# A change to a kernel

A Trainium2 kernel in raw Bass. Each change is traced through the code before it is run; then its result is given, and at the end why.

## The inputs

From the reference program:

~~~python
kernel_name = 'mk_audio_tower_d1_tok_audfeat1024_r4_b6c59b'
~~~

The reference program's inputs, by name, type and shape:

~~~text
x: float32 [8, 750, 256]
L0_attn_bind_key: float32 [256]
L0_attn_unbind_key: float32 [256]
L0_attn_gate: float32 [1]
L0_attn_decay: float32 []
L0_ffn_integration_weight: float32 [256]
L0_ffn_mu: float32 [256]
L0_ffn_router_w1: float32 [256, 64]
L0_ffn_router_b1: float32 [64]
L0_ffn_router_w2: float32 [64, 8]
L0_ffn_router_b2: float32 [8]
L0_ffn_halt_w1: float32 [256, 64]
L0_ffn_halt_b1: float32 [64]
L0_ffn_halt_w2: float32 [64, 1]
L0_ffn_halt_b2: float32 [1]
L0_ffn_expert_w1: float32 [8, 512, 64]
L0_ffn_expert_b1: float32 [8, 64]
L0_ffn_expert_w2: float32 [8, 64, 768]
L0_ffn_expert_b2: float32 [8, 768]
L0_ffn_shared_w1: float32 [512, 64]
L0_ffn_shared_b1: float32 [64]
L0_ffn_shared_w2: float32 [64, 768]
L0_ffn_shared_b2: float32 [768]
L0_ffn_shared_weight: float32 []
L0_ffn_refine_w1: float32 [256, 512]
L0_ffn_refine_b1: float32 [512]
L0_ffn_refine_w2: float32 [512, 256]
L0_ffn_refine_b2: float32 [256]
~~~

## The kernel

This version passes the check below. Parts that the changes do not touch are left out, as marked.

~~~python
import concourse.bass as bass
from concourse import mybir
from contextlib import ExitStack
P = 128
BATCH, SEQ, D = 8, 750, 256
SEG, DIL = 256, 2
NS = -(-SEQ // SEG)
NT = BATCH * NS
TAIL = (SEQ - (NS - 1) * SEG + DIL - 1) // DIL
E, HID, REF = 8, 64, 512
KD = D // P
EC = E * HID // P
PC = EC - 1
ORDER = [1, 2, 3, 4, 5, 6, 0, 7]
REP, NREP = 36, 4
MR = (NREP - 1) * REP + E
BR = 3
NX = 2 * NS
LATE = NT - 3
LN_EPS = 1e-5
_KEPT = [[("ident", P)],
         [("part", 3), ("decay", 1), ("gate", 1), ("sw", 1), ("b1r", 1),
# ... lines 23 to 26 left out
_STAGED = [[("bind", KD * D), ("unbind", KD * D)],
# ... lines 28 to 32 left out
_ALL = sum(_KEPT + _STAGED, [])
def _columns(groups):
    return sum(n for group in groups for _, n in group)
def _offsets():
    at, out = 0, {}
    for name, n in _ALL:
        out[name] = (at, n)
        at += n
    return out
OFF = _offsets()
NKEPT, NSTAGED = _columns(_KEPT), _columns(_STAGED)
TAN, RB = BR * BR * D, BR * D
NWORK = NS * (TAN + RB) + 3 * BR * D + 2 * D
class Tile:
    def __init__(self, b, s, low=None):
        self.b, self.s = b, s
        self.n = b * NS + s
        self.low = self.n if low is None else low
        self.x, self.turn = self.n % NX, self.n // NX
    def at(self, k):
        q, s = divmod(self.s + k, NS)
        return Tile(self.b + q, s, self.low + k)
    def exists(self):
        return not isinstance(self.n, int) or 0 <= self.n < NT
    def newest(self):
        return self.n == NT - 1
def passed(eng, sem, tile, back=0, per=1, step=None):
    step = per if step is None else step
    if tile.low - back < 0:
        assert isinstance(tile.n, int)
        return
    eng.wait_ge(sem, (tile.n - back) * per + step)
PARTS = [slice(0, 2), slice(2, EC)]
ENDS = [slice(0, HID), slice(HID, P)]
def audio_layer(nc, x, turned_x, params, out):
    fp32, f32r, bf16 = mybir.dt.float32, mybir.dt.float32r, mybir.dt.bfloat16
    u32 = mybir.dt.uint32
    ALU, ACT, AX = mybir.AluOpType, mybir.ActivationFunctionType, mybir.AxisListType
    ctx = ExitStack()
    with ctx:
        def sb(name, shape, dt=fp32):
            return ctx.enter_context(nc.sbuf_tensor(name, shape, dt))
        def ps(name, cols):
            return ctx.enter_context(nc.psum_tensor(name, [P, cols], fp32))
        def sem(name):
            return ctx.enter_context(nc.semaphore(name))
        par = sb("par", [P, NKEPT])
        work = sb("work", [P, NWORK])
        def pv(name, rows=P):
            a, n = OFF[name]
            return par[0:rows, a:a + n]
        def staged(name, rows=P):
            a, n = OFF[name]
            return work[0:rows, a - NKEPT:a - NKEPT + n]
# ... lines 87 to 93 left out
        w1r = pv("w1r").rearrange("p (k c m) -> p k c m", k=KD, c=1)
# ... lines 95 to 97 left out
        SK = HID + 2
# ... lines 99 to 146 left out
        xfT = sb("xfT", [P, KD, P])
        xj = [sb(f"xj_{w}", [P, KD, 2, P], f32r) for w in ("hi", "lo")]
        rh = sb("rh", [HID, P])
        lg = sb("lg", [P, E])
# ... lines 151 to 176 left out
        both = sb("both", [P, 2, D])
        x2 = sb("x2", [P, D])
        x2T = sb("x2T", [P, KD, P])
        rg = sb("rg", [P, REF // P, P])
        rgp = [sb(f"rg_{w}", [P, REF // P, P], f32r) for w in ("hi", "lo")]
        y = [sb(f"y{s}", [P, D]) for s in range(NS)]
        ctl = [ps("ctl0", 1024), ps("ctl1", 1024)]
        pa = ps("pa", 512)
        pb = ps("pb", 512)
        cd = ps("cd", 1024)
        pc, pd = cd[:, 0:512], cd[:, 512:1024]
        def refine_ps(o):
            return ctl[1][:, 512:1024] if o.low < LATE else pd
        def refined(o):
            return ctl[0][:, 3 * D:4 * D] if o.low < LATE else pa[:, 0:D]
# ... lines 192 to 214 left out
        vpe1_g, rs1_g, hx_g, vpe2_g, rs2_g, u0_g, bs_g, base_g, hl1_g, hl2_g, u1_g, rgl_g, x1l_g, xfl_g = (
            sem(n) for n in "vpe1_g rs1_g hx_g vpe2_g rs2_g u0_g bs_g base_g hl1_g hl2_g u1_g rgl_g x1l_g xfl_g".split())
        block = ctx.enter_context(nc.Block())
        def sides(n, f):
            return slice(0 if n else 1, 2 if f else 1)
        def pairs(tile, j, c):
            return mexp[tile.s][:, :, :].rearrange("p (c j) m -> p j c m", j=2)[:, j, c, :]
        def run(slot):
            for t in range(-3, NT + 3):
                slot(Tile(t // NS, t % NS))
        @block.sync
        def _(sp):
            def load(groups, i, dst, first, done, rows=P):
                a = _columns(groups[0:i])
                z = a + _columns(groups[i:i + 1])
                sp.dma_start(dst[0:rows, a:z], params[0:rows, first + a:first + z]).then_inc(done[i], 16)
            def staging(i, rows=P):
                load(_STAGED, i, work, NKEPT, stage_in, rows)
            def keeping(i):
                load(_KEPT, i, par, 0, par_in)
            def tile_in(tile):
                rows = TAIL if tile.s == NS - 1 else P
                src = x_pairs[bass.ds(tile.b * (SEQ // DIL) + tile.s * P, rows), 0:D]
                sp.dma_start(xa[tile.x][0:rows, :], src).then_inc(x_in[tile.x], 16)
            def turned_in(tile):
                sp.dma_start(xT[tile.s][:, :, :].rearrange("p k m -> p (k m)"),
                             turned_x[bass.ds(tile.n * P, P), :]).then_inc(xT_in[tile.s], 16)
# ... lines 242 to 259 left out
            def slot(t):
                z, o = t.at(4), t.at(-3)
                if z.exists() and z.low > 2:
                    passed(sp, att_ps, z, back=NX)
                    tile_in(z)
                    passed(sp, score_ps, z, back=NS)
                    turned_in(z)
                if o.exists():
                    passed(sp, y_v, o)
                    sp.dma_start(out[bass.ds(o.n * P, P), :], y[o.s][:, :]).then_inc(y_out[o.s], 16)
# ... lines 270 to 273 left out
        def _(pool):
            TT = nc.gpsimd.tensor_tensor
# ... lines 276 to 278 left out
            pool.wait_ge(par_in[1], 16)
            TT(ib[:, :], pv("iw"), pv("rb2"), ALU.mult).then_inc(set_pool, 1)
            pool.wait_ge(set_pool, 2)
            def mask_lo(tile, j, part, done, gl_v, read, back):
                passed(pool, gl_v, tile)
                passed(pool, read, tile, back=back, per=BR, step=j + 2)
                for i, c in enumerate([slice(0, 2), slice(2, PC)] if j == 0 else [slice(0, PC)]):
                    passed(pool, me_sb, tile, per=2, step=i + j + 1)
                    TT(hm[1][:, j, c, :], gl[:, c, part, :], pairs(tile, j, c), ALU.mult).then_inc(done, 1)
            def refine_lo(o):
                passed(pool, rgh_sb, o)
                passed(pool, rl2_ps, o, back=1)
                TT(rgp[1][:, :, :], rg[:, :, :], rgp[0][:, :, :].bitcast(fp32), ALU.subtract).then_inc(rgl_g, 1)
            def state_lo(tile, part, src, hi_sb, done, joint):
                passed(pool, hi_sb, tile)
                passed(pool, e_ps, joint, back=1, per=2)
                TT(xj[1][:, :, part, :], src[:, 0:KD, :], xj[0][:, :, part, :].bitcast(fp32),
                   ALU.subtract).then_inc(done, 1)
            def slot(t):
                e, f, n, m, o = t.at(2), t.at(1), t.at(-1), t.at(-2), t.at(-3)
                if f.exists():
                    passed(pool, xn_v, f)
                    passed(pool, mv2_v, f, back=1)
                    TT(hx[:, :], h[:, :], xn[:, :], ALU.add).then_inc(hx_g, 1)
                if t.exists():
                    for j in range(2):
                        mask_lo(t, j, 1, hl1_g, gl1_v, *((u2_ps, 2) if m.exists() else (u1_ps, 1)))
                if f.exists():
                    passed(pool, mv2_v, f)
                    TT(vpe2[:, :], mv2[:, 1:2], eps_t[:, :], ALU.add).then_inc(vpe2_g, 1)
                    passed(pool, vpe2_g, f)
                    TT(rs2[:, :], vpe2[:, :], mhalf_t[:, :], ALU.pow).then_inc(rs2_g, 1)
# ... lines 311 to 316 left out
                if f.exists():
                    passed(pool, mask_v, f)
                    passed(pool, y_v, f, back=NX)
                    TT(base[f.x][:, :], h2[:, :], xf[f.s][:, :], ALU.add).then_inc(bs_g, 1)
                    passed(pool, bs_g, f)
                    TT(base[f.x][:, :], base[f.x][:, :], ib[:, :], ALU.add).then_inc(base_g, 1)
                    passed(pool, x1_v, f, back=NS)
                    TT(u0[f.s][:, :], xf[f.s][:, :], pv("mu"), ALU.subtract).then_inc(u0_g, 1)
                if n.exists() and t.exists():
                    passed(pool, x1_v, n)
                    TT(vu[n.s][:, 1, :], x1[n.s][:, :], pv("mu"), ALU.subtract).then_inc(u1_g, 1)
                if n.exists():
                    after = (u1_ps, -1) if t.exists() else (u2_ps, 1)
                    for j in range(2):
                        mask_lo(n, j, 0, hl2_g, gl2_v, *after)
                if t.newest():
                    passed(pool, x1_v, t)
                    TT(vu[t.s][:, 1, :], x1[t.s][:, :], pv("mu"), ALU.subtract).then_inc(u1_g, 1)
                if o.exists() and not t.exists() and not o.newest():
                    refine_lo(o)
                if e.exists():
                    passed(pool, mv1_v, e)
                    TT(vpe1[:, :], mv1[:, 1:2], eps_t[:, :], ALU.add).then_inc(vpe1_g, 1)
                    passed(pool, vpe1_g, e)
                    TT(rs1[:, :], vpe1[:, :], mhalf_t[:, :], ALU.pow).then_inc(rs1_g, 1)
                if t.low == 0:
                    pool.wait_ge(stage_in[4], 16)
                    r2m = staged("r2").rearrange("p (c m) -> p c m", c=REF // P)
                    TT(r2m, r2m, pv("iw").unsqueeze(1).to_broadcast([P, REF // P, D]), ALU.mult).then_inc(set_pool, 1)
                    pool.wait_ge(set_pool, 3)
                    pool.wait_ge(set_act, 6)
# ... lines 348 to 351 left out
        def _(pe):
            mm = nc.tensor.matmul
            pe.wait_ge(par_in[0], 16)
            def bound_and_back(i):
                pe.wait_ge(stage_in[0], 16)
                for q in range(KD):
                    last = mm(pa[:, i * D:(i + 1) * D], bindm[:, q, i * P:(i + 1) * P], unbindm[:, q, :],
                              start=(q == 0), stop=(q == KD - 1))
                last.then_inc(set_pe, 1)
            def hidden(dst, rows, w, chunks, rhs, nk, done=None):
                for c in chunks:
                    for q in range(nk):
                        last = mm(dst[0:rows, c * P:(c + 1) * P], w[:, q, c, :], rhs[:, q, :],
                                  start=(q == 0), stop=(q == nk - 1))
                if done is not None:
                    last.then_inc(done, 1)
            def shared_control(dst, sab, done, ncols):
                for a in range(0, ncols, 512):
                    z = min(ncols, a + 512)
                    mm(dst[:, a:z], sab[:, 0, :], w2sa[:, a:z], start=True, stop=False)
                    last = mm(dst[:, a:z], sab[0:SK, 1, :], w2sb[:, a:z], start=False, stop=True)
                last.then_inc(done, 1)
            def spans(ncols):
                return [(a, min(ncols, a + 512)) for a in range(0, ncols, 512)]
            def expert_hi(dst, j, tile, hi_v, a, z):
                for c in range(PC):
                    if j == 0 and a == 0 and c == 2:
                        passed(pe, hi_v, tile, per=3, step=2)
                    for i in range(2):
                        mm(dst[:, a:z], hm[0][:, j, c, :], w2e[i][:, c, a:z], start=(c == 0 and i == 0), stop=False)
            def expert_end(dst, j, tile, end_v, ncols):
                passed(pe, end_v, tile, per=2, step=j + 1)
                for a, z in spans(ncols):
                    mm(dst[:, a:z], hm[0][:, j, PC, :], w2a[:, 1 + j, a:z], start=False, stop=False)
            def expert_lo(dst, j, tile, lo_g, end_sb, done, ncols):
                rows = MR if j == 0 else P
                passed(pe, lo_g, tile, per=3, step=2 * j + 1)
                for a, z in spans(ncols):
                    for c in range(PC):
                        if j == 0 and a == 0 and c == 2:
                            passed(pe, lo_g, tile, per=3, step=2)
                        mm(dst[:, a:z], hm[1][:, j, c, :], w2e[0][:, c, a:z], start=False, stop=False)
                passed(pe, end_sb, tile, per=2, step=j + 1)
                for a, z in spans(ncols):
                    last = mm(dst[:, a:z], end[tile.s][0:rows, j, :], w2b[0:rows, 1 + j, a:z], start=False, stop=True)
                last.then_inc(done, 1)
            def expert_control(dst, j, tile, hi_v, end_v, lo_g, end_sb, done, ncols):
                for a, z in spans(ncols):
                    expert_hi(dst, j, tile, hi_v, a, z)
                expert_end(dst, j, tile, end_v, ncols)
                expert_lo(dst, j, tile, lo_g, end_sb, done, ncols)
            def turned(n):
                for q in range(2 * KD):
                    src = (x1[n.s] if q < KD else vu[n.s][:, 0, :])[:, (q % KD) * P:(q % KD + 1) * P]
                    last = nc.tensor.transpose(pc[:, q * P:(q + 1) * P], src, ident)
                last.then_inc(x1T_ps, 1)
            def second_turned(m):
                passed(pe, x2_v, m)
                for q in range(KD):
                    last = nc.tensor.transpose(pc[:, q * P:(q + 1) * P], x2[:, q * P:(q + 1) * P], ident)
                last.then_inc(x2T_ps, 1)
            def refine_in(o):
                passed(pe, x2T_sb, o)
                if o.low < LATE:
                    passed(pe, u2_sb, o.at(1), per=BR)
                else:
                    passed(pe, me_sb, Tile(BATCH - 1, NS - 1), per=2)
                passed(pe, rg_sb, o, back=1)
                hidden(refine_ps(o), P, r1, range(REF // P), x2T, KD, rl1_ps)
            def refine_hi(o):
                if o.low == 0:
                    pe.wait_ge(set_pool, 4)
                passed(pe, rgh_sb, o)
                passed(pe, y_v, o, back=1)
                if o.low >= LATE:
                    passed(pe, e_sb, Tile(BATCH - 1, NS - 1).at(2), per=2)
                halves = [range(0, 2), range(2, REF // P)] if o.newest() else [range(REF // P)]
                for i, half in enumerate(halves):
                    if i:
                        passed(pe, rgh_sb, o, step=2)
                    for w in range(2):
                        for c in half:
                            mm(refined(o), rgp[0][:, c, :], r2[w][:, c, :], start=(w == 0 and c == 0), stop=False)
            def refine_lo(o):
                passed(pe, rgl_g, o)
                for c in range(REF // P):
                    if o.newest() and c == 2:
                        passed(pe, rgl_g, o, step=2)
                    last = mm(refined(o), rgp[1][:, c, :], r2[0][:, c, :], start=False, stop=(c == REF // P - 1))
                last.then_inc(rl2_ps, 1)
            def first_layer(dst, wx, w, chunks, n, f, joint, width):
                x = sides(n, f)
# ... lines 444 to 463 left out
            def joint_shared(n, f, joint):
                if n and f:
                    passed(pe, x1h_sb, joint.at(-2))
                    passed(pe, xfh_sb, joint)
                elif n:
                    passed(pe, x1T_sb, joint.at(-2))
                first_layer(pb, w1s_x, w1s, range(1), n, f, joint, 512).then_inc(s_ps, 1)
            def joint_experts(n, f, joint):
                passed(pe, e_sb, joint, back=1, per=2)
                first_layer(pa, w1e_x, w1e, range(EC // 2), n, f, joint, 2 * P).then_inc(e_ps, 1)
                first_layer(pc, w1e_x, w1e, range(EC // 2, EC), n, f, joint, 2 * P).then_inc(e_ps, 1)
            def halted(sh, col, done):
                mm(pb[:, 2 * P + col:2 * P + col + 1], sh[:, :], pv("w2h"), start=True, stop=True).then_inc(done, 1)
            def exponentials_turned(e, f):
                if e.exists():
                    passed(pe, ex_sb, e)
                    if f.exists():
                        passed(pe, e_sb, f, per=2)
                    nc.tensor.transpose(pc[:, 0:P], ex[:, :], ident).then_inc(eT_ps, 1)
            def slot(t):
# ... lines 484 to 496 left out
                if t.exists():
# ... lines 498 to 510 left out
                    else:
                        passed(pe, u1_sb, t, back=1, per=BR, step=2)
                    expert_hi(ctl[1], 0, t, hm1_v, 0, 2 * D)
                if f.exists():
                    if f.low == 0:
# ... lines 516 to 520 left out
                    for q in range(KD):
                        last = mm(pd[:, 0:D], holo[f.s][:, q, :], mix[:, q, :], start=(q == 0), stop=(q == KD - 1))
                    last.then_inc(retr_ps, 1)
                if o.exists() and t.exists():
                    if f.exists():
                        passed(pe, scan_v, f)
                    else:
                        passed(pe, me_sb, t, per=2)
                    second_turned(o)
                if t.exists():
                    expert_end(ctl[1], 0, t, en1_v, 2 * D)
                    expert_lo(ctl[1], 0, t, hl1_g, eb1_sb, u1_ps, 2 * D)
                if o.exists() and t.exists():
                    refine_in(o)
                if t.exists():
                    passed(pe, hm1_v, t, per=3)
                    passed(pe, u1_sb, t, per=BR, step=1)
                    if t.low == 0:
                        pe.wait_ge(set_dve, 3)
                    expert_hi(ctl[0], 1, t, hm1_v, 0, 2 * D)
                if f.exists():
                    passed(pe, xf_v, f)
                    for q in range(KD):
                        last = nc.tensor.transpose(pd[:, q * P:(q + 1) * P], xf[f.s][:, q * P:(q + 1) * P], ident)
                    last.then_inc(xfT_ps, 1)
                if t.exists():
                    expert_end(ctl[0], 1, t, en1_v, 2 * D)
                    expert_lo(ctl[0], 1, t, hl1_g, eb1_sb, u1_ps, 2 * D)
                if f.exists():
                    passed(pe, xfT_sb, f)
                    passed(pe, xfh_sb, f)
                    if f.low == 0:
                        pe.wait_ge(par_in[1], 16)
                    hidden(pd, HID, w1r, range(1), xfT, KD, rh_ps)
                if n.exists() and t.exists():
                    passed(pe, x1_v, n)
                    if o.exists():
                        passed(pe, x2T_sb, o)
                    elif f.exists():
                        passed(pe, scan_v, f)
                    turned(n)
                if f.exists():
                    passed(pe, rh_sb, f)
                    mm(pd[:, 0:E], rh[:, :], pv("w2r", HID), start=True, stop=True).then_inc(lg_ps, 1)
                if o.exists() and not last_in:
                    refine_hi(o)
                    refine_lo(o)
                if f.exists() or n.exists() and t.exists():
                    if f.low == 0:
                        pe.wait_ge(par_in[2], 16)
                    if f.low == 1:
                        pe.wait_ge(set_dve, 4)
                    if t.exists():
                        passed(pe, th1_sb, t)
                    if m.exists():
                        passed(pe, th2_sb, m)
                    joint_shared(n.exists(), f.exists(), f)
                    joint_experts(n.exists(), f.exists(), f)
                if z.exists():
                    pe.wait_ge(xT_in[z.s], 16 * (z.b + 1))
                    if f.exists():
                        passed(pe, mask_v, f)
                    else:
                        passed(pe, smax_v, z, back=1)
                    for q in range(KD):
                        last = mm(pd[:, 0:P], xT[z.s][:, q, :], xT[z.s][:, q, :], start=(q == 0), stop=(q == KD - 1))
                    last.then_inc(score_ps, 1)
                if n.exists():
                    passed(pe, sl2_v, n)
                    if t.exists():
                        passed(pe, u1_sb, t, per=BR, step=2)
                        passed(pe, rg_sb, n, back=2)
                    else:
                        passed(pe, u2_sb, n, back=1, per=BR)
                    shared_control(ctl[1], sab2, u2_ps, 3 * D)
                    if not f.exists():
                        halted(sh2, 0, halt2_ps)
                if n.exists():
# ... lines 599 to 613 left out
                if e.exists():
# ... lines 615 to 619 left out
                    pe.wait_ge(x_in[e.x], 16 * (e.turn + 1))
                    mm(pd[:, 0:D], eT[:, :], xa[e.x][:, :], start=True, stop=True).then_inc(att_ps, 1)
                    if e.low == 0:
                        bound_and_back(0)
# ... lines 624 to 677 left out
                if m.exists() and not t.exists():
                    passed(pe, x2T_sb, m, back=1)
                    second_turned(m)
                if m.exists() and not f.exists():
                    refine_in(m)
            run(slot)
        @block.scalar
        def _(act):
            AF = nc.scalar.activation
            def rates():
                act.wait_ge(par_in[1], 16)
                AF(dcol, pv("decay"), ACT.Exp, scale=-1.0)
                AF(swc, pv("sw"), ACT.Exp, scale=-1.0).then_inc(set_act, 1)
            def constants():
                AF(identb[:, :], ident, ACT.Copy)
                act.wait_ge(stage_in[1], 16)
                AF(expandb[:, :, :].rearrange("p c m -> p (c m)"), staged("expand", E), ACT.Copy)
                act.wait_ge(stage_in[2], 16)
                AF(w2b[:, :, :].rearrange("p c m -> p (c m)"), staged("w2b"), ACT.Copy).then_inc(set_act, 1)
            def first_weight():
                act.wait_ge(par_in[2], 16)
                AF(w1s_x[0][:, :, :, :], w1s[:, 0:KD, :, :], ACT.Copy)
                AF(w1e_x[0][:, :, :, :], w1e[:, 0:KD, :, :], ACT.Copy).then_inc(set_act, 1)
            def routed_weight():
                act.wait_ge(stage_in[5], 16)
                AF(w2e[0][:, :, :].rearrange("p c m -> p (c m)"), staged("w2e"), ACT.Copy).then_inc(set_act, 1)
            def refine_units(o):
                passed(act, rl1_ps, o)
                passed(act, rgl_g, o, back=1)
                for c in range(REF // P):
                    a = OFF["rb1"][0] + c
                    last = AF(rg[:, c, :], refine_ps(o)[:, c * P:(c + 1) * P], ACT.Gelu, bias=par[:, a:a + 1])
                    if o.newest() and c % 2:
                        last.then_inc(rg_sb, 1)
                        passed(act, rg_sb, o, step=1 + c // 2)
                        passed(act, rl2_ps, o, back=1)
                        AF(rgp[0][:, c - 1:c + 1, :], rg[:, c - 1:c + 1, :], ACT.Copy).then_inc(rgh_sb, 1)
                if not o.newest():
                    last.then_inc(rg_sb, 1)
                    passed(act, rg_sb, o)
                    passed(act, rl2_ps, o, back=1)
                    AF(rgp[0][:, :, :], rg[:, :, :], ACT.Copy).then_inc(rgh_sb, 1)
            def softplus_of(m, t):
                nc.scalar.preload_act_table_set("softplus")
                if m.exists():
                    passed(act, u2_sb, m, per=BR)
                    AF(rb[m.s][:, :, :], rb[m.s][:, :, :], ACT.Softplus).then_inc(sp2_sb, 1)
                if t.exists():
                    passed(act, u1_sb, t, per=BR)
                    passed(act, x1_v, t, back=1)
                    AF(pq[:, :, 0, :], rb[t.s][:, :, :], ACT.Softplus).then_inc(sp1_sb, 1)
            def table_of_gelus():
                nc.scalar.preload_act_table_set("gelu_and_others")
            def state(dst, src, cols, tile, ps_sem, done):
                passed(act, ps_sem, tile)
                AF(dst[:, :, :].rearrange("p k m -> p (k m)"), src[:, 0:cols], ACT.Copy).then_inc(done, 1)
            def state_hi(part, src, tile, done, joint):
                passed(act, e_ps, joint, back=1, per=2)
                AF(xj[0][:, :, part, :], src[:, 0:D].rearrange("p (k m) -> p k m", k=KD), ACT.Copy).then_inc(done, 1)
            def shared_units(tile, part, s_sb, sh, sab, halt_ps, sl_v, joint):
                passed(act, s_ps, joint)
                passed(act, halt_ps, tile, back=1)
                passed(act, sl_v, tile, back=1)
                s = slice(part * P, (part + 1) * P)
                AF(sh[:, :], pb[:, s], ACT.Gelu, bias=pv("b1s"))
                AF(sab[0:HID, :, :], pb[0:HID, s].unsqueeze(1).to_broadcast([HID, 2, P]), ACT.Gelu,
                   bias=pv("b1s", HID)).then_inc(s_sb, 1)
            def expert_units(n, f, joint):
                x = sides(n, f)
                for c in range(EC):
                    passed(act, e_ps, joint, per=2, step=c // 2 + 1)
                    a = OFF["b1e"][0] + c
                    src = (pa, pc)[c // 2][:, (c % 2) * 2 * P:(c % 2 + 1) * 2 * P].rearrange("p (h m) -> p h m", h=2)
                    last = AF(ge[:, c, x, :], src[:, x, :], ACT.Gelu, bias=par[:, a:a + 1])
                    if c % 2:
                        last.then_inc(e_sb, 1)
            def hi_part(tile, part, joint, gh_sb, gl_v):
                passed(act, e_sb, joint, per=2)
                passed(act, gl_v, tile, back=1)
                AF(gh[:, :, part, :], ge[:, :, part, :], ACT.Copy).then_inc(gh_sb, 1)
            def end_hi(tile, j, hi_v, done):
                passed(act, hi_v, tile, per=3, step=2 + j)
                r = ENDS[j]
                AF(end[tile.s][r, j, :], hm[0][r, j, PC, :].bitcast(fp32), ACT.Copy).then_inc(done, 1)
            def unit(tile, j, done, ps_sem, ctl_t, kinds):
                passed(act, ps_sem, tile, per=BR, step=j + 1)
                AF(tan[tile.s][:, 1:kinds, j, :],
                   ctl_t[:, D:kinds * D].rearrange("p (a d) -> p a d", a=kinds - 1), ACT.Tanh, scale=0.5)
                AF(rb[tile.s][:, j, :], ctl_t[:, 0:D], ACT.Copy).then_inc(done, 1)
            def gates(m):
                passed(act, u2_sb, m, per=BR)
                passed(act, tw_sb, m)
                passed(act, w3_v, m)
                passed(act, prod_v, m, back=1)
                for j in range(BR):
                    w = w3[m.s][:, j:j + 1]
                    last = AF(gw[:, j, :], tan[m.s][:, 1, j, :], ACT.Identity, scale=w, bias=w)
                last.then_inc(gate_sb, 1)
            def halts(tile, col, th, halt_ps, done):
                passed(act, halt_ps, tile)
                AF(th[:, tile.s:tile.s + 1], pb[:, 2 * P + col:2 * P + col + 1], ACT.Tanh, scale=0.5,
                   bias=hb2h).then_inc(done, 1)
            def softmaxed(e):
                nc.scalar.preload_act_table_set("exp_and_others")
                passed(act, smax_v, e)
                passed(act, eT_ps, e, back=1)
                AF(ex[:, :], sc[:, :], ACT.Exp, scale=-1.0, bias=nmx[:, e.s:e.s + 1],
                   accum_out=esum[:, e.s:e.s + 1]).then_inc(ex_sb, 1)
            def slot(t):
                z, e, f, n, m, o = t.at(3), t.at(2), t.at(1), t.at(-1), t.at(-2), t.at(-3)
                last_in = n.exists() and not t.exists()
                if f.exists() and f.low == 0:
                    table_of_gelus()
                    constants()
                if t.exists():
                    if t.low == 0:
                        act.wait_ge(set_dve, 3)
                    if t.low == 2:
                        act.wait_ge(set_pool, 4)
                    passed(act, sums_v, t, back=NS)
                    unit(t, 0, u1_sb, u1_ps, ctl[0], 2)
                    if m.exists():
                        gates(m)
                if o.exists() and t.exists():
                    passed(act, rl1_ps, o, back=1)
                    state(x2T, pc, D, o, x2T_ps, x2T_sb)
                if t.exists():
                    end_hi(t, 0, hm1_v, eb1_sb)
                    halts(t, 1, th1, halt1_ps, th1_sb)
                    if m.exists() and not n.newest():
                        halts(m, 0, th2, halt2_ps, th2_sb)
                    end_hi(t, 1, hm1_v, eb1_sb)
                    unit(t, 1, u1_sb, u1_ps, ctl[1], 2)
                if t.exists() and e.exists():
                    table_of_gelus()
                if o.exists():
                    if m.exists() and not n.exists():
                        softplus_of(m, t)
                        passed(act, rl1_ps, o, back=1)
                        state(x2T, pc, D, o, x2T_ps, x2T_sb)
                        table_of_gelus()
                    refine_units(o)
                if f.exists():
                    passed(act, e_ps, f, back=1, per=2)
                    passed(act, rh_ps, f, back=1)
                    passed(act, xfl_g, f, back=1)
                    state(xfT, pd, D, f, xfT_ps, xfT_sb)
                    state_hi(1, pd, f, xfh_sb, f)
                    passed(act, rh_ps, f)
                    AF(rh[:, :], pd[0:HID, 0:P], ACT.Gelu, bias=pv("b1r", HID)).then_inc(rh_sb, 1)
                    if f.low == 0:
                        routed_weight()
                if t.exists():
                    unit(t, 2, u1_sb, u1_ps, ctl[0], 2)
                if n.exists() and t.exists():
                    passed(act, e_ps, f, back=1, per=2)
                    passed(act, x1l_g, n, back=1)
                    state(x1T, pc, 2 * D, n, x1T_ps, x1T_sb)
                    if f.exists():
                        state_hi(0, pc, n, x1h_sb, f)
                if t.exists():
                    softplus_of(m, t)
                    table_of_gelus()
                if n.exists() and t.exists():
                    shared_units(n, 0, s2_sb, sh2, sab2, halt2_ps, sl2_v, f)
                elif f.exists():
                    shared_units(f, 1, s1_sb, sh1, sab1, halt1_ps, sl1_v, f)
                if f.exists() or n.exists() and t.exists():
                    if t.exists():
                        passed(act, hm1_v, t, per=3)
                        passed(act, gl1_v, t)
                    if m.exists():
                        passed(act, gl2_v, m)
                    expert_units(n.exists(), f.exists(), f)
                if n.exists() and t.exists():
                    hi_part(n, 0, f, gh2_sb, gl2_v)
                if e.exists():
                    passed(act, eT_ps, e)
                    passed(act, att_ps, e, back=1)
                    AF(eT[:, :], pc[:, 0:P], ACT.Copy).then_inc(eT_sb, 1)
                if n.exists():
                    passed(act, pq1_v, n)
                    unit(n, 0, u2_sb, u2_ps, ctl[1], 3)
                if f.exists() and n.exists():
                    shared_units(f, 1, s1_sb, sh1, sab1, halt1_ps, sl1_v, f)
                if n.exists():
                    end_hi(n, 0, hm2_v, eb2_sb)
# ... lines 865 to 872 left out
                if e.exists():
                    passed(act, att_ps, e)
                    passed(act, rinv_v, e)
                    passed(act, hx_g, e, back=1)
                    AF(h[:, :], pd[:, 0:D], ACT.Copy, scale=rinv[:, :]).then_inc(h_sb, 1)
                if f.exists():
                    passed(act, mT_ps, f)
                    passed(act, u2_ps, f, back=NS, per=BR)
                    AF(end[f.s][0:MR, :, :], pc[0:MR, 0:2 * P].rearrange("p (j m) -> p j m", j=2), ACT.Copy)
                    AF(maskT[:, :, :].rearrange("p j m -> p (j m)"), pc[0:E, 0:2 * P], ACT.Copy).then_inc(mT_sb, 1)
                if f.exists():
                    hi_part(f, 1, f, gh1_sb, gl1_v)
# ... lines 885 to 898 left out
                if f.exists():
                    passed(act, en2_v, f, back=NS, per=2)
                    passed(act, hl2_g, f, back=NS, per=3)
                    for i, (lo, hi) in enumerate(((0, 4), (4, 8))):
                        passed(act, me_ps, f, per=2, step=i + 1)
                        AF(mexp[f.s][:, lo:hi, :].rearrange("p c m -> p (c m)"), cd[:, lo * P:hi * P],
                           ACT.Copy).then_inc(me_sb, 1)
                    if f.low == 0:
                        act.wait_ge(stage_in[3], 16)
                        AF(w2a[:, :, :].rearrange("p c m -> p (c m)"), staged("w2a"), ACT.Copy).then_inc(set_act, 1)
                        first_weight()
                if t.newest() or m.exists() and not n.exists():
# ... lines 911 to 914 left out
                if t.low == 0:
                    act.wait_ge(set_pool, 3)
                    AF(r2[0][:, :, :].rearrange("p c m -> p (c m)"), staged("r2"), ACT.Copy).then_inc(set_act, 1)
            run(slot)
        @block.vector
        def _(dve):
            V = nc.vector
            links = [0]
            def link(ins):
                links[0] += 1
                ins.then_inc(dve_link, 1)
                dve.wait_ge(dve_link, links[0])
# ... lines 927 to 937 left out
            def rates():
                dve.wait_ge(par_in[1], 16)
                dve.wait_ge(set_act, 1)
                link(V.tensor_scalar(dcol, dcol, 1.0, None, ALU.add))
                link(V.reciprocal(dcol, dcol))
                link(V.tensor_scalar(decays[:, :], decays[:, :], dcol, None, ALU.mult))
            def branch_rates():
                link(V.tensor_scalar(swc, swc, 1.0, None, ALU.add))
                link(V.reciprocal(swc, swc))
                link(V.tensor_scalar(omsw, swc, -1.0, 1.0, ALU.mult, ALU.add))
                V.tensor_scalar(homsw, omsw, 0.5, None, ALU.mult)
                link(V.tensor_scalar(nomsw, omsw, -0.5, None, ALU.mult))
                for s in range(NS):
                    link(V.tensor_copy(w3[s][:, 0:1], swc))
                link(V.tensor_scalar(hb2h, pv("hb2"), 0.5, None, ALU.mult))
            part = [par[:, OFF["part"][0] + i:OFF["part"][0] + i + 1] for i in range(3)]
            def gated_mix():
                dve.wait_ge(set_pe, 2)
                V.tensor_scalar(mix[:, :, :].rearrange("p k m -> p (k m)"), pa[:, :], pv("gate"), None,
                                ALU.mult).then_inc(set_dve, 1)
            def shared_weight_low(ks):
                dve.wait_ge(set_act, 2)
                w2bm = staged("w2b").rearrange("p (k m) -> p k m", k=3)
                for k in ks:
                    last = V.scalar_tensor_tensor(w2b[:, k, :], w2b[:, k, :].bitcast(fp32), part[k], w2bm[:, k, :],
                                                  ALU.mult, ALU.add)
                return last
            def first_weight_low():
                dve.wait_ge(set_act, 5)
                V.tensor_tensor(w1s_x[1][:, :, :, :], w1s[:, 0:KD, :, :], w1s_x[0][:, :, :, :].bitcast(fp32), ALU.subtract)
                V.tensor_tensor(w1e_x[1][:, :, :, :], w1e[:, 0:KD, :, :], w1e_x[0][:, :, :, :].bitcast(fp32),
                                ALU.subtract).then_inc(set_dve, 1)
            def routed_weight_low():
                dve.wait_ge(set_act, 3)
                flat = [w[:, :, :].rearrange("p c m -> p (c m)") for w in w2e]
                V.tensor_tensor(flat[1], staged("w2e"), flat[0].bitcast(fp32), ALU.subtract).then_inc(set_dve, 1)
            def shared_lo(tile, s_sb, sh, sab, done):
                passed(dve, s_sb, tile)
                V.tensor_tensor(sab[HID:P, 0, :], sh[0:HID, :], sab[0:HID, 0, :].bitcast(fp32), ALU.subtract).then_inc(done, 1)
            def mask_hi(tile, j, part, joint, done, read, back):
                passed(dve, read, tile, back=back, per=BR, step=j + 2)
                for i, c in enumerate(PARTS if j == 0 else [slice(0, EC)]):
                    passed(dve, me_sb, tile, per=2, step=i + j + 1)
                    passed(dve, e_sb, joint, per=2, step=i + j + 1)
                    V.tensor_tensor(hm[0][:, j, c, :], ge[:, c, part, :], pairs(tile, j, c), ALU.mult).then_inc(done, 1)
            def end_lo(tile, j, part, gl_v, hi_v, done):
                passed(dve, gl_v, tile)
                passed(dve, hi_v, tile, per=3, step=2 + j)
                r = ENDS[j]
                V.tensor_tensor(hm[0][ENDS[1 - j], j, PC, :], gl[r, PC, part, :], mexp[tile.s][r, 2 * PC + j, :],
                                ALU.mult).then_inc(done, 1)
            def part_lo(tile, part, gh_sb, gl_v, read):
                passed(dve, gh_sb, tile)
                passed(dve, read, tile, back=1, per=3)
                V.tensor_tensor(gl[:, :, part, :], ge[:, :, part, :], gh[:, :, part, :].bitcast(fp32),
                                ALU.subtract).then_inc(gl_v, 1)
            def last_refine_lo(o):
                passed(dve, rl2_ps, o, back=1)
                for i in range(2):
                    passed(dve, rgh_sb, o, step=1 + i)
                    c = slice(2 * i, 2 * i + 2)
                    V.tensor_tensor(rgp[1][:, c, :], rg[:, c, :], rgp[0][:, c, :].bitcast(fp32),
                                    ALU.subtract).then_inc(rgl_g, 1)
            def output(o):
                passed(dve, rl2_ps, o)
                passed(dve, base_g, o)
                if o.b > 0:
                    dve.wait_ge(y_out[o.s], 16 * o.b)
                V.tensor_tensor(y[o.s][:, :], refined(o), base[o.x][:, :], ALU.add).then_inc(y_v, 1)
            def gated(t):
                passed(dve, sp1_sb, t)
                V.scalar_tensor_tensor(pq[:, :, 1, :], tan[t.s][:, 1, :, :], 1.0, pq[:, :, 0, :], ALU.add,
                                       ALU.mult).then_inc(pq1_v, 1)
            def weighted(t):
                passed(dve, pq1_v, t)
                link(V.tensor_scalar(acc[:, :, :], pq[:, 0, :, :], w3[t.s][:, 0:1], None, ALU.mult))
                for j in range(1, BR):
                    link(V.scalar_tensor_tensor(acc[:, :, :], pq[:, j, :, :], w3[t.s][:, j:j + 1], acc[:, :, :],
                                                ALU.mult, ALU.add))
            def moved(t):
                passed(dve, th1_sb, t)
                link(V.tensor_scalar(nh[:, :], th1[:, t.s:t.s + 1], -0.5, -0.5, ALU.mult, ALU.add))
                passed(dve, u0_g, t)
                link(V.scalar_tensor_tensor(vu[t.s][:, :, :], acc[:, :, :], nh[:, :],
                                            u0[t.s][:, :].unsqueeze(1).to_broadcast([P, 2, D]), ALU.mult, ALU.mult))
                V.scalar_tensor_tensor(x1[t.s][:, :], vu[t.s][:, 1, :], 0.05, xf[t.s][:, :], ALU.mult,
                                       ALU.add).then_inc(x1_v, 1)
            def gates(m):
                if m.low == 0:
                    dve.wait_ge(set_pool, 4)
                passed(dve, u2_sb, m, per=BR)
                if m.low < NT - 2:
                    passed(dve, gate_sb, m)
                    return
                for j in range(BR):
                    last = V.tensor_scalar(gw[:, j, :], tan[m.s][:, 1, j, :], 1.0, w3[m.s][:, j:j + 1], ALU.add, ALU.mult)
                link(last)
            def velocity_gates(m):
                V.scalar_tensor_tensor(tan[m.s][:, 0, :, :], tan[m.s][:, 2, :, :], 1.0, gw[:, :, :], ALU.add, ALU.mult)
            def products(m):
                passed(dve, sp2_sb, m)
                V.tensor_tensor(tan[m.s][:, 1, :, :], rb[m.s][:, :, :], gw[:, :, :], ALU.mult).then_inc(prod_v, 1)
                passed(dve, prod_v, m)
            def summed(m):
                link(V.tensor_tensor(both[:, :, :], tan[m.s][:, 0:2, 0, :], tan[m.s][:, 0:2, 1, :], ALU.add))
                V.tensor_tensor(both[:, :, :], both[:, :, :], tan[m.s][:, 0:2, 2, :], ALU.add).then_inc(sums_v, 1)
            def second_moved(m):
                passed(dve, u1_g, m)
                passed(dve, sums_v, m)
                link(V.tensor_tensor(both[:, :, :], both[:, :, :], vu[m.s][:, :, :], ALU.mult))
                passed(dve, th2_sb, m)
                V.tensor_scalar(h2c[:, :], th2[:, m.s:m.s + 1], 0.025, 0.025, ALU.mult, ALU.add)
                link(V.scalar_tensor_tensor(t1[:, :], both[:, 0, :], 0.5, both[:, 1, :], ALU.mult, ALU.subtract))
                passed(dve, x2T_ps, m, back=1)
                V.scalar_tensor_tensor(x2[:, :], t1[:, :], h2c[:, :], x1[m.s][:, :], ALU.mult,
                                       ALU.add).then_inc(x2_v, 1)
            def slot(t):
                z, e, f, n, m, o = t.at(3), t.at(2), t.at(1), t.at(-1), t.at(-2), t.at(-3)
# ... lines 1056 to 1067 left out
                if t.exists():
                    last_ps, back = (u2_ps, 2) if m.exists() else (u1_ps, 1)
                    mask_hi(t, 1, 1, t, hm1_v, last_ps, back)
                    for j in range(2):
                        end_lo(t, j, 1, gl1_v, hm1_v, en1_v)
                if f.exists():
                    passed(dve, retr_ps, f)
                    passed(dve, hx_g, f)
                    passed(dve, base_g, f, back=1)
                    link(V.tensor_tensor(h2[:, :], pd[:, 0:D], hx[:, :], ALU.add))
                    link(V.bn_stats(st[:, :], h2[:, :]))
                    passed(dve, rs2_g, f, back=1)
                    V.bn_aggr(mv2[:, :], st[:, :]).then_inc(mv2_v, 1)
                if n.exists() and t.exists():
                    weighted(n)
                if f.exists():
                    passed(dve, rs2_g, f)
                    passed(dve, mv2_v, f)
                    V.tensor_scalar(xf[f.s][:, :], h2[:, :], mv2[:, 0:1], rs2[:, :], ALU.subtract,
                                    ALU.mult).then_inc(xf_v, 1)
                    if f.low == 0:
                        branch_rates()
                        shared_weight_low(range(1))
                    if f.low == 1:
                        first_weight_low()
                if n.exists() and t.exists():
                    moved(n)
                if m.exists() and not last_in:
                    gates(m)
                    velocity_gates(m)
                if f.exists():
                    passed(dve, lg_ps, f)
                    link(V.tensor_tensor(lg[:, :], pd[:, 0:E], pv("b2r"), ALU.add))
                    link(V.max(top[:, :], lg[:, :]))
                    second = top[:, 1:2]
                    V.tensor_scalar(over[:, :], lg[:, :], second, None, ALU.is_gt)
                    V.tensor_scalar(tied[:, :], lg[:, :], second, None, ALU.is_equal)
                    link(V.tensor_scalar(need[:, :], top[:, 0:1], second, 1.0, ALU.is_equal, ALU.add))
                    link(V.tensor_tensor_scan(count[:, :], ones[:, 0:E], tied[:, :], 0.0, ALU.mult, ALU.add))
                    link(V.scalar_tensor_tensor(chosen[:, :], count[:, :], need[:, :], tied[:, :], ALU.is_le, ALU.mult))
                    link(V.tensor_tensor(chosen[:, :], chosen[:, :], over[:, :], ALU.add))
                    link(V.tensor_tensor_scan(place[:, :], ones[:, 0:E], chosen[:, :], 0.0, ALU.mult, ALU.add))
                    passed(dve, mT_ps, f, back=1)
                    copies = [P, NREP, E]
                    for j in range(2):
                        last = V.scalar_tensor_tensor(
                            mask[:, j, :].rearrange("p (r m) -> p r m", r=NREP)[:, :, 0:E],
                            place[:, :].unsqueeze(1).to_broadcast(copies), float(j + 1),
                            chosen[:, :].unsqueeze(1).to_broadcast(copies), ALU.is_equal, ALU.mult)
                    last.then_inc(mask_v, 1)
                    link(V.scalar_tensor_tensor(side[:, :], place[:, :], 1.5, chosen[:, :], ALU.subtract, ALU.mult))
                    passed(dve, tw_sb, f, back=1)
                    V.scalar_tensor_tensor(side[:, :], lg[:, :], -2.0, side[:, :], ALU.mult, ALU.mult,
                                           accum_out=dif[:, :]).then_inc(dif_v, 1)
                    if f.low == 0:
                        shared_weight_low(range(1, 2))
                if o.exists() and t.exists():
                    output(o)
                if m.exists() and not last_in and not t.newest():
                    products(m)
                    summed(m)
                if t.newest():
                    gated(t)
                    weighted(t)
                if n.exists() and t.exists():
                    shared_lo(n, s2_sb, sh2, sab2, sl2_v)
                    mask_hi(n, 0, 0, f, hm2_v, u1_ps, -1)
                if t.newest():
                    moved(t)
                if z.exists():
# ... lines 1138 to 1158 left out
                if f.exists():
# ... lines 1160 to 1164 left out
                    V.tensor_scalar(w3[f.s][:, 1:2], tw[:, :], homsw, homsw, ALU.mult, ALU.add)
                    V.tensor_scalar(w3[f.s][:, 2:3], tw[:, :], nomsw, homsw, ALU.mult, ALU.add).then_inc(w3_v, 1)
                    passed(dve, w3_v, f)
                if e.exists():
# ... lines 1169 to 1201 left out
def _pack(i):
# ... lines 1203 to 1235 left out
    twice = lambda w: np.tile(w, (P // HID, 1))
# ... lines 1237 to 1253 left out
def _turned(x):
    import numpy as np
    rows = np.zeros((BATCH, NS * P, D), np.float32)
    rows[:, 0:SEQ // DIL] = x[:, ::DIL]
    tiles = rows.reshape(NT, P, KD, P).transpose(0, 3, 2, 1)
    return np.ascontiguousarray(tiles).reshape(NT * P, KD * P)
def kernel(**inputs):
# ... lines 1261 to 1268 left out
    args = [nc.dram_tensor(n, a.shape, _mybir.dt.from_np(a.dtype), kind="ExternalInput").ap()
            for n, a in arrays.items()]
    out = nc.dram_tensor("out_dram", (NT * P, D), _mybir.dt.float32, kind="ExternalOutput").ap()
# ... lines 1272 to 1275 left out
~~~

## The check

Each version is built for the chip and then run in the instruction-level simulator with its race detector on. The run must end, and the outputs must be finite and agree with the reference within bounds. A version can fail by a data race, a semaphore race, a deadlock, NaN or inf, wrong values, a read of memory that it has not written, or a refusal by the build. The simulator fills memory that was never written with NaN and refuses most reads of bytes that still belong to an earlier tile.

## Change 1, to the kernel above

~~~diff
--- before.py
+++ after.py
@@ -545,13 +545,13 @@
                     last.then_inc(xfT_ps, 1)
                 if t.exists():
                     expert_end(ctl[0], 1, t, en1_v, 2 * D)
-                    expert_lo(ctl[0], 1, t, hl1_g, eb1_sb, u1_ps, 2 * D)
                 if f.exists():
                     passed(pe, xfT_sb, f)
-                    passed(pe, xfh_sb, f)
                     if f.low == 0:
                         pe.wait_ge(par_in[1], 16)
-                    hidden(pd, HID, w1r, range(1), xfT, KD, rh_ps)
+                    hidden(pd[:, D:D + P], HID, w1r, range(1), xfT, KD, rh_ps)
+                if t.exists():
+                    expert_lo(ctl[0], 1, t, hl1_g, eb1_sb, u1_ps, 2 * D)
                 if n.exists() and t.exists():
                     passed(pe, x1_v, n)
                     if o.exists():
@@ -561,7 +561,7 @@
                     turned(n)
                 if f.exists():
                     passed(pe, rh_sb, f)
-                    mm(pd[:, 0:E], rh[:, :], pv("w2r", HID), start=True, stop=True).then_inc(lg_ps, 1)
+                    mm(pd[:, D + P:D + P + E], rh[:, :], pv("w2r", HID), start=True, stop=True).then_inc(lg_ps, 1)
                 if o.exists() and not last_in:
                     refine_hi(o)
                     refine_lo(o)
@@ -714,9 +714,10 @@
                         AF(rgp[0][:, c - 1:c + 1, :], rg[:, c - 1:c + 1, :], ACT.Copy).then_inc(rgh_sb, 1)
                 if not o.newest():
                     last.then_inc(rg_sb, 1)
-                    passed(act, rg_sb, o)
-                    passed(act, rl2_ps, o, back=1)
-                    AF(rgp[0][:, :, :], rg[:, :, :], ACT.Copy).then_inc(rgh_sb, 1)
+            def refine_rounded(o):
+                passed(act, rg_sb, o)
+                passed(act, rl2_ps, o, back=1)
+                AF(rgp[0][:, :, :], rg[:, :, :], ACT.Copy).then_inc(rgh_sb, 1)
             def softplus_of(m, t):
                 nc.scalar.preload_act_table_set("softplus")
                 if m.exists():
@@ -817,14 +818,18 @@
                         state(x2T, pc, D, o, x2T_ps, x2T_sb)
                         table_of_gelus()
                     refine_units(o)
+                    if not f.exists() and not o.newest():
+                        refine_rounded(o)
                 if f.exists():
                     passed(act, e_ps, f, back=1, per=2)
                     passed(act, rh_ps, f, back=1)
                     passed(act, xfl_g, f, back=1)
                     state(xfT, pd, D, f, xfT_ps, xfT_sb)
+                    if o.exists():
+                        refine_rounded(o)
                     state_hi(1, pd, f, xfh_sb, f)
                     passed(act, rh_ps, f)
-                    AF(rh[:, :], pd[0:HID, 0:P], ACT.Gelu, bias=pv("b1r", HID)).then_inc(rh_sb, 1)
+                    AF(rh[:, :], pd[0:HID, D:D + P], ACT.Gelu, bias=pv("b1r", HID)).then_inc(rh_sb, 1)
                     if f.low == 0:
                         routed_weight()
                 if t.exists():
@@ -1097,7 +1102,7 @@
                     velocity_gates(m)
                 if f.exists():
                     passed(dve, lg_ps, f)
-                    link(V.tensor_tensor(lg[:, :], pd[:, 0:E], pv("b2r"), ALU.add))
+                    link(V.tensor_tensor(lg[:, :], pd[:, D + P:D + P + E], pv("b2r"), ALU.add))
                     link(V.max(top[:, :], lg[:, :]))
                     second = top[:, 1:2]
                     V.tensor_scalar(over[:, :], lg[:, :], second, None, ALU.is_gt)
~~~

### Trace

**Step 1. The hunks.**
- PE, router hidden layer: `passed(pe, xfh_sb, f)` is removed. The output moves from `pd[:, 0:P]` to `pd[:, D:D + P]`, columns 256 to 383. The call now comes before `expert_lo(ctl[0], 1, t, ...)`.
- PE, router logits: the output moves from `pd[:, 0:E]` to `pd[:, D + P:D + P + E]`, columns 384 to 391.
- ACT, `refine_units`: the rounding copy into `rgp[0]`, with its waits on `rg_sb` and `rl2_ps`, becomes `refine_rounded(o)`.
- ACT, slot: `refine_rounded` is called straight after `refine_units` when f does not exist and o is not the newest. When f and o both exist it is called between `state(xfT, ...)` and `state_hi(1, pd, f, ...)`. The `rh` Gelu reads `pd[0:HID, D:D + P]`.
- DVE: the logits are read at `pd[:, 384:392]`.

**Step 2. Bounds and banks.** `cd` has 1024 fp32 columns, two 2 KiB banks, and `pd` is `cd[:, 512:1024]`, the second. Inside `pd`, the transposes of `xf` fill columns 0 to 255, the hidden layer 256 to 383, the logits 384 to 391. All end below 512. Each matmul stays in one bank, but all three regions are in the same bank. Writer and reader agree: `hidden` has M = 64, so it writes partitions 0 to 63, and the Gelu reads rows 0:HID of the same columns. The logits are written on 128 partitions and read on 128.

**Step 3. Does `start=True` of the moved hidden layer harm the transposed state?** It clears has_written bits over the bank on the written quadrants, not data. The state in columns 0 to 255 was written by finished transposes and nothing accumulates onto it. The values survive, so this closes for data.

**Step 4. Is the coverage of `refine_rounded` complete?** NS = 3, NT = 24.
- t = 3: o = 0, f = 4. It is called in the f branch.
- t = 22: o = 19, f = 23. Called in the f branch.
- t = 23: o = 20, f = 24 does not exist, o is not newest. Called right after `refine_units`.
- t = 25: o = 22. Same path.
- t = 26: o = 23 is newest. Inside `refine_units` the two half copies increment `rgh_sb`, and neither call runs.

Each tile rounds once as before, so the `rgh_sb` counts are unchanged. When f exists, o is at most 19, so the unguarded `if o.exists()` cannot double the newest tile.

**Step 5. Can the later rounding make a cycle?** For o = 0, t = 3, ACT now waits `xfT_ps` of f = 4 before rounding. PE issues those transposes before `refine_hi(o)`, which waits `rgh_sb`. They need `xf_v` of f, which DVE produces after `mv2_v` and Pool's `rs2_g`. In the printed Pool slot both come before the omitted lines 311 to 316, and DVE waits for no `rgh_sb` on that path. `rl2_ps` for o - 1 comes from the previous slot. PE then needs `xfT_sb`, which ACT gives before rounding. No cycle appears in the printed lines. Pool's own wait on `rgh_sb` in this range is in lines left out; ACT reaches the rounding without needing `xfh_sb` or `xfl_g` of f, only `xfl_g` of the tile before.

**Step 6. The moved `expert_lo`.** It writes `ctl[0]` columns 0 to 511, a different bank from `pd`. It continues the group opened by `expert_hi(ctl[0], 1, ...)`, and `hidden` touches only `pd`, so the bits of `ctl[0]` stay. `unit(t, 2, ...)` still waits `u1_ps` at its third step. Its `last.then_inc(u1_ps, 1)` stays in the same order among the increments of `u1_ps`.

**Step 7. What did `passed(pe, xfh_sb, f)` order?** ACT runs this sequence:
- `state(xfT, pd, D, f, xfT_ps, xfT_sb)` reads `pd[:, 0:256]` and increments `xfT_sb`.
- `state_hi(1, pd, f, xfh_sb, f)` reads `pd[:, 0:256]` again, on 128 partitions, and increments `xfh_sb`.

PE runs `passed(pe, xfT_sb, f)` and then `hidden(pd[:, D:D + P], ...)`. In the old version PE also waited for `xfh_sb`, so both reads were finished. The new columns do not overlap the bytes that `state_hi` reads, so no state value is overwritten.

**Step 8. Is anything else keeping `state_hi` and `hidden` apart?** PE's remaining waits here are `xfT_sb` and, for f = 0, `par_in[1]`. `expert_end` before it waits `en1_v` of t, which needs only earlier ACT work. None follows `xfh_sb` of f. In the other direction, `state_hi` waits only `e_ps` with back=1, from the previous slot's joint layer. ACT's `passed(act, rh_ps, f)` stands after `state_hi`, so it orders the Gelu and not this read. Neither access is therefore ordered before the other.

Take t = -1, f = 0: `xfT_sb` reaches 1, PE may start its two matmuls on partitions 0 to 63 of `pd`'s bank, and ACT starts reading all 128 partitions of that bank. No o exists, so the two are released together. For t = 3 and f = 4, `refine_rounded(0)` goes between them on ACT, which only shifts the time; it adds no semaphore relation with `hidden`.

The Trainium skill's PSUM page says that a TensorE write and a ScalarE read of one bank and quadrant at once raise a collision, disjoint columns included, and that colliding readers mostly get wrong data. Here quadrants 0 and 1 are shared.

**Step 9. The remaining readers of `pd`.** The logits matmul waits `rh_sb`, and ACT increments it after `state_hi` and the Gelu in its FIFO, so those reads are over. DVE waits `lg_ps`. The score matmul into `pd[:, 0:P]` waits `mask_v` of f, which follows DVE's logit read. The late uses of `pd` by `refine_ps` need o at least 21, hence t at least 24, when f does not exist. These stay ordered.

**Step 10. Weighing.** The rounding move and the moved `expert_lo` show no fault. The removed `xfh_sb` wait leaves PE's hidden-layer write and ACT's `state_hi` read unordered in one PSUM bank and the same quadrants, from f = 0 on and in every slot with f. Addresses are disjoint, so a check of bytes alone would find nothing, but the bank rule is broken. The forecast is a PSUM bank conflict reported as a race.

Verdict before the run: it fails with a data race (chance of passing: 9 in 100).

### Result

The version failed with a data race.

~~~text
PsumBankConflict: PSUM bank conflict (core 0): PE WRITE(cd) and the earlier Activation READ(cd) both use PSUM bank 7, partitions 0-31, and nothing orders them: the earlier instruction is Activation instruction #11 and engine PE is only synchronized with Activation instructions through #10.
Prior Instruction I-6868 : ACT Activation out=[dt.float32r@xj_hi_set+128:[[512, 128], [256, 2], [1, 128]]] in=[dt.float32@cd_set+512:[[1024, 128], [1, 256]], 0, 1, 0] func=ActivationFunctionType.Copy  update:S[xfh_sb]++1
Current Instruction I-1403 :  PE Matmult wait:S[par_in1]>=16 out=[dt.float32@cd_set+768:[[1024, 64], [1, 128]]] in=[dt.float32@xfT_set:[[256, 128], [1, 128]], dt.float32@par_set+930:[[4642, 128], [1, 64]]] start_tensor_calc=True stop_tensor_calc=False tile_size=(128, 64) tile_position=(0, 0) 
~~~

## Trying a fix

Steps 7 and 8 found it: PE's write at `cd_set+768` is `hidden`, the Activation read at `cd_set+512` is `state_hi`, both in bank 7. A repair must order that read first; `passed(pe, xfh_sb, f)` does so and leaves every moved call in place.

~~~diff
--- before.py
+++ after.py
@@ -548,4 +548,5 @@
                 if f.exists():
                     passed(pe, xfT_sb, f)
+                    passed(pe, xfh_sb, f)
                     if f.low == 0:
                         pe.wait_ge(par_in[1], 16)
~~~

PE starts `hidden` only after `state_hi` has finished with the bank. The risk to check is a cycle: `xfh_sb` follows `refine_rounded(o)`, as it followed the same copy inside `refine_units` before the change, and that needs `rg_sb` of o and `rl2_ps` of o - 1. ACT itself and the previous slot supply these, so none needs `hidden` or the later `expert_lo`. The counts do not change. What remains is an unseen dependency in the lines left out, which is unlikely to matter. Chance of passing: 90 in 100.

The patched version passed the check.

The patched version passed, so the restored wait gives the missing order and no cycle appeared; it was not run on a chip. It cures the fault. It gives up the overlap of `hidden` with `state_hi`, and where o exists `hidden` also waits for `refine_rounded(o)`. Calling that after `state_hi` would drop the second wait, which no run tested. The try's "must order that read first" is too strong: ACT could instead wait for `rh_ps` of f before `state_hi`, which would put the read after `hidden`; no run tested that. No hunk was tested alone, and the forecast on left-out lines was a guess.

## Why change 1 failed

The deciding rule, in the message and in the Trainium skill's PSUM page, is that two engines may not use one bank and quadrant unordered, disjoint columns included. Before the change `passed(pe, xfh_sb, f)` kept `hidden` behind ACT's last read of the transposed state. By that page a chip is harmed when the accesses overlap: PSUM_COLLISION and mostly wrong data for the reader. Chip behaviour was not run.

The trace in hindsight. The forecast was right. Steps 7 and 8 decided it and hold.

Step 9 is false in "need o at least 21, hence t at least 24": `refine_in(m)` under `m.exists() and not f.exists()` writes `pd` for tile 21 already at t = 23, with m two tiles behind t as in the other printed slots. Its conclusion stands, since f does not exist there either.

The failing run settles the bank doubt only. Step 5 rests partly on left-out Pool lines; the patched version ran to the end with the moved rounding and the moved `expert_lo` in place, so neither deadlocks there. No second fault showed.

To carry over. When a PSUM output moves to free columns and a wait on another engine's read is dropped, check whether the new columns share the bank and quadrant with that read, and whether some remaining wait orders the two, in either direction; one that puts the writer second must cover the reader's last instruction rather than its first.
